# A change to a kernel

A Trainium2 kernel in raw Bass. Each change is traced through the code before it is run; then its result is given, and at the end why.

## The inputs

The reference program's inputs, by name, type and shape:

~~~text
x: float32 [16, 256, 256]
ctx_1024: float32 [16, 256, 256]
mask_BxS2_if1: int32 [16, 256]
L0_attn_w_qkv: float32 [768, 256]
L0_attn_w_proj: float32 [256, 256]
L0_attn_q_norm_w: float32 [16]
L0_attn_k_norm_w: float32 [16]
L0_xattn_Wq: float32 [256, 256]
L0_xattn_Wk: float32 [256, 256]
L0_xattn_Wv: float32 [256, 256]
L0_xattn_Wo: float32 [256, 256]
L0_ffn_routing_token: float32 [256]
L0_ffn_gamma_l: float32 [256]
L0_ffn_w1_l: float32 [128, 256]
L0_ffn_b1_l: float32 [128]
L0_ffn_w2_l: float32 [256, 128]
L0_ffn_b2_l: float32 [256]
L0_ffn_gamma_h: float32 [256]
L0_ffn_w1_h: float32 [1024, 256]
L0_ffn_b1_h: float32 [1024]
L0_ffn_w2_h: float32 [256, 1024]
L0_ffn_b2_h: float32 [256]
~~~

## The kernel

This version passes the check below. Parts that the changes do not touch are left out, as marked.

~~~python
from contextlib import ExitStack
import numpy as np
import concourse.bass as bass
from concourse import mybir
B, T, D, H = 16, 256, 256, 16
HD = D // H
P = 128
TT = T // P
C = D // P
HC = P // HD
TERMS_Q = (0, 0, 0, 1, 1, 2)
TERMS_K = (0, 1, 2, 0, 1, 0)
# ... lines 13 to 17 left out
VW = 32
HG = 4
NG = H // HG
FCH = 9
LIGHT = FCH - 1
BIG = -1e30
NORM_EPS, LN_EPS = 1e-6, 1e-5
def build(nc, io):
    f32, bf16, i32 = mybir.dt.float32, mybir.dt.bfloat16, mybir.dt.int32
    ALU, ACT, AX = mybir.AluOpType, mybir.ActivationFunctionType, mybir.AxisListType
    ctx = ExitStack()
    with ctx:
        def sb(name, shape, dt=f32):
            return ctx.enter_context(nc.sbuf_tensor(name, shape, dt))
        def sem(name):
            return ctx.enter_context(nc.semaphore(name))
        wqk1 = sb("wqk1", [P, C, 2 * D]); wv1 = sb("wv1", [P, C, D]); wo1 = sb("wo1", [P, C, D])
        wq2 = sb("wq2", [P, C, D]); wk2 = sb("wk2", [P, C, D]); wv2 = sb("wv2", [P, C, D])
        wo2 = sb("wo2", [P, C, D])
        w1 = sb("w1", [P, C, FCH * P]); w2 = sb("w2", [P, FCH, D])
        b1 = sb("b1", [P, FCH]); b2 = sb("b2", [P, 2, D]); b2sum = sb("b2sum", [P, D])
        gam = sb("gam", [P, 2, C])
        cs = sb("cs", [P, TT, 2, HD // 2])
# ... lines 41 to 58 stand in the diff
        half_ = sb("half_", [P, TT, 2 * H])
        nat = [None] + [[sb(f"nat{a}{s}", [P, 3, C * T], bf16) for s in "qk"] for a in (1, 2)]
        rest = [None] + [[sb(f"rest{a}{s}", [P, C * T]) for s in "qk"] for a in (1, 2)]
        stk = [None] + [[sb(f"stk{a}{s}", [K_ALL, H, T], bf16) for s in "qk"] for a in (1, 2)]
        va = [None] + [sb(f"va{a}", [P, TT, H, VW]) for a in (1, 2)]
# ... lines 64 to 66 left out
        mp = [None] + [sb(f"mp{a}", [P, TT, 3, H], bf16) for a in (1, 2)]
        mT = [None] + [sb(f"mT{a}", [3 * H, T], bf16) for a in (1, 2)]
        pr = sb("pr", [P, 2 * HG, 3 * P])
        oT = [None] + [sb(f"oT{a}", [P, NG, T]) for a in (1, 2)]
        rden = [None] + [sb(f"rden{a}", [P, TT, H]) for a in (1, 2)]
        on = [None] + [sb(f"on{a}", [P, TT, D]) for a in (1, 2)]
        onT = [None] + [sb(f"onT{a}", [P, C, T]) for a in (1, 2)]
        g = sb("g", [P, FCH, T])
        nd = [None] + [[nc.dram_tensor(f"nd{a}{s}", [3, C, P, T], bf16) for s in "qk"] for a in (1, 2)]
        md = [None] + [nc.dram_tensor(f"md{a}", [3, H * T], bf16) for a in (1, 2)]
        kb = nc.dram_tensor("kb", [B, T], bf16)
# ... lines 78 to 83 stand in the diff
        s_kb = sem("keybias_stored"); s_pool = sem("pool_step")
        s_xT = sem("xT_loaded"); s_ctxT = sem("ctxT_loaded"); s_x0 = sem("x0_loaded")
        s_qk1 = sem("qk1_ready"); s_sq = sem("squares_ready"); s_ss = sem("dve_ss"); s_rr = sem("rr_ready"); s_ms = sem("meansq_ready")
        s_qn = sem("qn_ready"); s_rot = sem("pool_rot"); s_rope = sem("rope_ready")
        s_v = two("v_ready"); s_va = two("va_ready")
        s_nat = two("nat_ready"); s_hi = two("hi_ready"); s_rest = two("dve_rest"); s_mid = two("dve_mid")
# ... lines 90 to 92 left out
        s_st = two("scoresT_ready"); s_exp = two("exp_ready"); s_prob = two("probs_ready")
        s_pv = two("out_ready"); s_oT = two("outT_copied"); s_ott = two("outtok_ready")
        s_rd = two("dve_rden"); s_on = two("on_ready"); s_ont = two("onT_ready"); s_onT = two("onT_copied")
        s_o = [None, sem("proj1_ready"), sem("proj2_ready"), sem("ffn_ready")]
        s_y = [None] + [sem(f"dve_y{a}") for a in (1, 2, 3)]
        s_bn = [None] + [sem(f"dve_bn{a}") for a in (1, 2, 3)]
        s_mv = [None] + [sem(f"dve_mv{a}") for a in (1, 2, 3)]
        s_rs = [None] + [sem(f"dve_rs{a}") for a in (1, 2, 3)]
        s_ve = [None] + [sem(f"var{a}_ready") for a in (1, 2, 3)]
# ... lines 102 to 108 stand in the diff
                return
            eng.wait_ge(s, value)
        def wait_apart(eng, *waits):
            waits = [(s, v if isinstance(v, int) else eng.to_reg(v)) for s, v in waits]
# ... lines 113 to 126 stand in the diff
            def load(dst, src, s):
                sp.dma_start(dst, src).then_inc(s, 16)
            load(maski[:, :], io["mask"], s_kb)
# ... lines 130 to 159 left out
            def maxima(a, b):
                wait_apart(sp, (s_mT[a], b + 1))
                wait_apart(sp, (s_ml[a], 16 * b))
                load(md[a].ap().rearrange("p (h t) -> (p h) t", h=H), mT[a][:, :], s_md[a])
                wait_apart(sp, (s_md[a], 16 * (b + 1)))
                load(stk[a][0][ROW_MAX:ROW_MAX + 3, :, :], md[a].ap().rearrange("p (h t) -> p h t", h=H), s_ml[a])
            def tokens(dram, b):
                return dram[bass.ds(b, 1)].rearrange("o (t p) d -> p (o t) d", p=P)
# ... lines 168 to 196 stand in the diff
                    sp.wait_ge(s_nd[a][s], 16 * B)
                sp.wait_ge(s_md[a], 16 * B)
        @block.tensor
        def _(pe):
            def mm(out, lhsT, rhs, start, stop, check=False):
                return nc.tensor.matmul(out, lhsT, rhs, start=start, stop=stop, skip_group_check=check)
            def tok_proj(out, src, t, w, lo, n):
                for c in range(C):
                    last = mm(out, src[:, c, t * P:(t + 1) * P], w[:, c, lo:lo + n], c == 0, c == C - 1)
                return last
            def dim_proj(out, w, lo, src):
                for c in range(C):
                    last = mm(out, w[:, c, lo:lo + P], src[:, c, :], c == 0, c == C - 1)
                return last
            def four_transposes(k, src):
                for c in range(C):
                    for t in range(TT):
# ... lines 214 to 240 stand in the diff
                    last = dim_proj(bank[2][:, c * T:(c + 1) * T], wq2, c * P, x1T)
                last.then_inc(s_nat[2], 1)
# ... lines 243 to 297 stand in the diff
                        h = HG * gr + j
                        out = bank[OT_BANK][VW * j:VW * (j + 1), :]
                        if key == 0:
                            mm(out[:, 0:T], va[a][:, 0, h, :], pr[:, h % (2 * HG), 0:T], True, False, True)
# ... lines 302 to 327 stand in the diff
                    wait(pe, s_y[3], b)
                if t == 0:
                    pe.wait_ge(s_g, FCH * b + j + 1)
                last = mm(bank[FFN_BANK][:, t * D:(t + 1) * D], g[:, j, t * P:(t + 1) * P], w2[:, j, :],
# ... lines 332 to 435 stand in the diff
                    act.wait_ge(s_x[2], TT * b + t + 1)
                    nc.scalar.activation(sq2[:, t, :], xo[2][:, t, :], ACT.Square,
                                         accum_out=ss2[:, t:t + 1]).then_inc(s_ss2, 1)
# ... lines 439 to 461 stand in the diff
                dve.wait_ge(s_mx[a], H * (b + 1))
                V.tensor_copy(nm[a][:, 0, :], mx[a][:, :, 0])
                V.tensor_tensor(nm[a][:, 1, :], mx[a][:, :, 1], mx[a][:, :, 2], ALU.min).then_inc(s_nm[a], 1)
# ... lines 465 to 470 left out
                V.tensor_copy(mp[a][:, :, 1, :], nr[a][:, :, :]).then_inc(s_nm[a], 1)
                dve.wait_ge(s_nm[a], 4 * b + 4)
                V.tensor_tensor(mp[a][:, :, 2, :], nr[a][:, :, :], mp[a][:, :, 1, :], ALU.subtract).then_inc(s_mp[a], 1)
# ... lines 474 to 480 stand in the diff
                V.tensor_copy(oT[a][:, gr, :], bank[OT_BANK][:, 0:T]).then_inc(s_oT[a], 1)
# ... lines 482 to 488 stand in the diff
                    V.tensor_tensor(on[a][:, t, :].rearrange("p (h d) -> p h d", d=HD), o[:, :, 0:HD],
                                    rden[a][:, t, :].rearrange("p (h o) -> p h o", o=1).to_broadcast([P, H, HD]),
                                    ALU.mult).then_inc(s_on[a], 1)
            def layer_norm(a, b, k, resid):
# ... lines 493 to 502 left out
                dve.wait_ge(s_mv[a], TT * (b + 1))
                wait(dve, s_rs[a], b)
                V.tensor_scalar(ve[a][:, :], mv[a][:, :, 1], LN_EPS, None, ALU.add).then_inc(s_ve[a], 1)
# ... lines 506 to 511 stand in the diff
                    wait(dve, s_out, 16 * b)
                for t in range(TT):
                    V.tensor_scalar(xo[a][:, t, :], y[a][:, t, :], mv[a][:, t, 0:1], rstd[a][:, t:t + 1],
                                    ALU.subtract, ALU.mult).then_inc(s_x[a], 1)
            def scale2(b):
                dve.wait_ge(s_ss2, TT * (b + 1))
                wait(dve, s_sc2, b)
                V.tensor_scalar(ssm[:, :], ss2[:, :], 1e-24, None, ALU.max).then_inc(s_ssm, 1)
                dve.wait_ge(s_sc2, b + 1)
# ... lines 521 to 570 stand in the diff
            V.tensor_scalar(maskf[:, :], maskf[:, :], 0.0, None, ALU.is_equal).then_inc(s_setup, 1)
            dve.wait_ge(s_setup, 2)
# ... lines 573 to 585 left out
            for t in range(TT):
                for s in range(2):
                    for half in range(2):
                        d = slice(half * h2, (half + 1) * h2)
                        V.tensor_tensor(ropeC[:, t, s, d], cs[:, t, 0, :], nw[:, s, d], ALU.mult).then_inc(s_setup, 1)
# ... lines 591 to 597 stand in the diff
            h2 = HD // 2
            def power(out, base, done, ready, b):
                pool.wait_ge(ready, b + 1)
# ... lines 601 to 654 stand in the diff
            G.memset(half_[:, :, :], -0.5)
            G.memset(cmask[:, :, :], 0.0).then_inc(s_pool, 1)
            for a in (1, 2):
                G.memset(va[a][:, :, :, :], 0.0).then_inc(s_pool, 1)
            pool.wait_ge(s_pool, 5)
# ... lines 660 to 673 stand in the diff
    import numpy as _np
    import concourse.bacc as _bacc
# ... lines 676 to 678 left out
    half = HD // 2
# ... lines 680 to 694 left out
    feed, io = {}, {}
# ... lines 696 to 698 left out
        io[name] = nc.dram_tensor(f"in_{name}", value.shape, _mybir.dt.from_np(value.dtype), kind="ExternalInput").ap()
# ... lines 700 to 703 left out
~~~

## The check

Each version is built for the chip and then run in the instruction-level simulator with its race detector on. The run must end, and the outputs must be finite and agree with the reference within bounds. A version can fail by a data race, a semaphore race, a deadlock, NaN or inf, wrong values, a read of memory that it has not written, or a refusal by the build. The simulator fills memory that was never written with NaN and refuses most reads of bytes that still belong to an earlier tile. The race detector takes semaphore waits and drains, with what follows from them, as order. Queue order serves between TensorE's matmuls and transposes, except in the row-tile case below; on another engine it does not order a compute instruction's write after an earlier compute instruction's read, whatever the distance. It also counts as data races, when nothing orders them, two engines on one PSUM bank and 32-partition quadrant, reads included; two matmuls from different row tiles of one tiling mode into one bank and quadrant; and two Pool instructions in which different Q7 cores both read or both write the same 16 partitions, the cores being counted from each operand's start partition. A wait on an engine's compute instruction covers its earlier compute instructions. Most reads of SBUF or PSUM bytes last written under another tensor's name are refused, padding included.

## Change 1, to the kernel above

~~~diff
--- before.py
+++ after.py
@@ -41,18 +41,18 @@
         nw = sb("nw", [P, 2, HD])
         ropeC = sb("ropeC", [P, TT, 2, HD]); ropeS = sb("ropeS", [P, TT, 2, HD])
         idf = sb("idf", [P, P]); idb = sb("idb", [P, P], bf16)
-        cmask = sb("cmask", [P, 3, P], bf16)
+        cmask = sb("cmask", [P, 2, P], bf16)
         maski = sb("maski", [B, T], i32); maskf = sb("maskf", [B, T]); maskb = sb("maskb", [B, T], bf16)
         xT = sb("xT", [P, C, T]); ctxT = sb("ctxT", [P, C, T]); x1T = sb("x1T", [P, C, T])
         xnT = sb("xnT", [P, C, T])
-        x0 = sb("x0", [P, TT, D])
+        x0 = sb("x0", [P, TT, D]); x1c = sb("x1c", [P, TT, D])
         y = [None, sb("y1", [P, TT, D]), sb("y2", [P, TT, D]), sb("y3", [P, TT, D])]
         st = [None] + [sb(f"st{a}", [P, TT, 6]) for a in (1, 2, 3)]
         mv = [None] + [sb(f"mv{a}", [P, TT, 2]) for a in (1, 2, 3)]
         rstd = [None] + [sb(f"rstd{a}", [P, TT]) for a in (1, 2, 3)]
         ve = [None] + [sb(f"ve{a}", [P, TT]) for a in (1, 2, 3)]
         xo = [None, sb("x1", [P, TT, D]), sb("x2", [P, TT, D]), sb("x3", [P, TT, D])]
-        sq = sb("sq", [P, TT, 2 * D]); ss = sb("ss", [P, TT, 2 * H]); rr = sb("rr", [P, TT, 2 * H]); ms = sb("ms", [P, TT, 2 * H])
+        sq = sb("sq", [P, TT, 2 * D]); ss = sb("ss", [P, TT, 2 * H]); rr = sb("rr", [P, TT, 2 * H]); ms = sb("ms", [P, TT, 2 * H]); nt = sb("nt", [P, TT, 2 * H])
         qn = sb("qn", [P, TT, 2 * D]); rot = sb("rot", [P, TT, 2 * D]); qr = sb("qr", [P, TT, 2 * D])
         sq2 = sb("sq2", [P, TT, D]); ss2 = sb("ss2", [P, TT]); xn = sb("xn", [P, TT, D])
         x2b = sb("x2b", [P, TT, D]); rr2 = sb("rr2", [P, TT]); ssm = sb("ssm", [P, TT])
@@ -78,6 +78,8 @@
         bank = [ctx.enter_context(nc.psum_tensor(f"bank{i}", [P, 512], f32)) for i in range(8)]
         bankb = [bk[:, :].bitcast(bf16) for bk in bank]
         FFN_BANK, OT_BANK = 7, 6
+        MAX_BANK, TOK_BANK, DIM_BANK, PROJ_BANK = (None, 5, 3), (None, 2, 4), (None, 2, 2), (None, 6, 3)
+        SPLIT_BANK = (None, (4, 5), (2, 3))
         def two(name):
             return [None, sem(name + "1"), sem(name + "2")]
         s_weights = sem("weights_loaded"); s_const = sem("consts_ready"); s_setup = sem("setup_step")
@@ -102,7 +104,7 @@
         s_x = [None] + [sem(f"x{a}_ready") for a in (1, 2, 3)]
         s_x1t = sem("x1T_ready"); s_x1T = sem("x1T_copied")
         s_ss2 = sem("ss2_ready"); s_sc2 = sem("scale2_ready"); s_ssm = sem("ssm_ready"); s_xn = sem("xn_ready")
-        s_xnt = sem("xnT_ready"); s_xnT = sem("xnT_copied"); s_x2b = sem("x2b_ready")
+        s_xnt = sem("xnT_ready"); s_xnT = sem("xnT_copied"); s_x2b = sem("x2b_ready"); s_x1c = sem("x1c_ready"); s_new = sem("dve_newton")
         s_h = sem("hidden_ready"); s_g = sem("gelu_ready"); s_out = sem("out_stored")
         def wait(eng, s, value):
             if isinstance(value, int) and value <= 0:
@@ -113,14 +115,15 @@
             eng.wait_ge(s_const, 1)
             for s, value in waits:
                 wait(eng, s, value)
-        def iterations(eng, step):
-            step(0, True, False, False)
-            step(1, True, True, False)
-            with eng.Fori(2, B - 1) as i:
-                step(i, True, True, True)
-            step(B - 1, True, True, True)
-            step(B, False, True, True)
-            step(B + 1, False, False, True)
+        def live(b):
+            return not isinstance(b, int) or 0 <= b < B
+        def iterations(step, eng):
+            for i in range(-1, 4):
+                step(i)
+            with eng.Fori(4, B - 2) as i:
+                step(i)
+            for i in range(B - 2, B + 3):
+                step(i)
         block = ctx.enter_context(nc.Block())
         @block.sync
         def _(sp):
@@ -168,29 +171,28 @@
             def dims(dram, b):
                 return dram[bass.ds(b, 1)].rearrange("o (c p) t -> p (o c) t", p=P)
             NSTK = [0, 2 * len(TERMS_Q), 2 * len(TERMS_Q) + 1]
-            def step(i, self_, cross, ffn):
-                if self_:
+            def step(i):
+                if live(i):
                     wait_apart(sp, (s_y[1], i))
                     load(x0[:, :, :], tokens(io["x"], i), s_x0)
-                if cross:
+                    maxima(1, i)
+                if live(i - 1):
                     stacks(2, i - 1)
-                if self_:
-                    stacks(1, i)
-                    if not isinstance(i, int) or i + 1 < B:
-                        wait_apart(sp, (s_v[1], i + 1))
-                        load(xT[:, :, :], dims(io["xT"], i + 1), s_xT)
+                if live(i):
                     wait_apart(sp, (s_v[2], i))
                     load(ctxT[:, :, :], dims(io["ctxT"], i), s_ctxT)
-                if cross:
+                if live(i - 3):
+                    wait_apart(sp, (s_x[3], TT * (i - 2)))
+                    load(tokens(io["out"], i - 3), xo[3][:, :, :], s_out)
+                if live(i - 1):
                     maxima(2, i - 1)
-                if self_:
-                    maxima(1, i)
-                if ffn:
-                    b = i - 2
-                    wait_apart(sp, (s_x[3], TT * (b + 1)))
-                    load(tokens(io["out"], b), xo[3][:, :, :], s_out)
+                if live(i + 1):
+                    stacks(1, i + 1)
+                if live(i + 2):
+                    wait_apart(sp, (s_v[1], i + 2))
+                    load(xT[:, :, :], dims(io["xT"], i + 2), s_xT)
             load(xT[:, :, :], dims(io["xT"], 0), s_xT)
-            iterations(sp, step)
+            iterations(step, sp)
             sp.wait_ge(s_out, 16 * B)
             for a in (1, 2):
                 for s in range(2):
@@ -214,27 +216,25 @@
                         last = nc.tensor.transpose(bank[k][:, c * T + t * P:c * T + (t + 1) * P],
                                                    src[:, t, c * P:(c + 1) * P], idf[:, :])
                 return last
-            def qkv1(b):
+            def qk1(b):
                 pe.wait_ge(s_xT, 16 * (b + 1))
                 for t in range(TT):
-                    wait(pe, (s_onT[1], s_y[1])[t], b)
-                    tok_proj(bank[t][:, :], xT, t, wqk1, 0, 2 * D).then_inc(s_qk1, 1)
-                wait(pe, s_on[1], TT * b)
-                for t in range(TT):
-                    last = tok_proj(bank[4][:, t * D:(t + 1) * D], xT, t, wv1, 0, D)
+                    tok_proj(bank[(1, 4)[t]][:, :], xT, t, wqk1, 0, 2 * D).then_inc(s_qk1, 1)
+            def v1(b):
+                for t in range(TT):
+                    last = tok_proj(bank[0][:, t * D:(t + 1) * D], xT, t, wv1, 0, D)
                 last.then_inc(s_v[1], 1)
             def transpose_x1(b):
                 pe.wait_ge(s_x[1], TT * (b + 1))
-                four_transposes(5, xo[1]).then_inc(s_x1t, 1)
-            def qkv2(b, self_):
+                four_transposes(6, xo[1]).then_inc(s_x1t, 1)
+            def qkv2(b):
                 pe.wait_ge(s_ctxT, 16 * (b + 1))
+                wait(pe, s_y[2], b)
                 for c in range(C):
                     last = dim_proj(bank[3][:, c * T:(c + 1) * T], wk2, c * P, ctxT)
                 last.then_inc(s_nat[2], 1)
-                if self_:
-                    pe.wait_ge(s_va[1], b + 2)
-                for t in range(TT):
-                    last = tok_proj(bank[4][:, t * D:(t + 1) * D], ctxT, t, wv2, 0, D)
+                for t in range(TT):
+                    last = tok_proj(bank[0][:, t * D:(t + 1) * D], ctxT, t, wv2, 0, D)
                 last.then_inc(s_v[2], 1)
                 pe.wait_ge(s_x1T, b + 1)
                 for c in range(C):
@@ -243,55 +243,55 @@
             def transpose_xn(b):
                 pe.wait_ge(s_xn, TT * (b + 1))
                 four_transposes(5, xn).then_inc(s_xnt, 1)
-            def hidden(b, j, cross):
+            def hidden(b, j):
                 k = 4 + j % 2
                 if j == 0:
                     pe.wait_ge(s_xnT, b + 1)
-                    if cross:
-                        pe.wait_ge(s_va[2], b + 2)
+                    if live(b + 3):
+                        pe.wait_ge(s_qn, TT * (b + 4))
                 elif j >= 2:
                     pe.wait_ge(s_g, FCH * b + j - 1)
                 dim_proj(bank[k][:, 0:T], w1, j * P, xnT).then_inc(s_h, 1)
-            def transpose_qk1(b, cross):
+            def transpose_qk1(b):
                 pe.wait_ge(s_rope, TT * (b + 1))
-                if cross:
-                    pe.wait_ge(s_rest[2], 2 * b)
+                wait(pe, s_g, FCH * (b - 2))
                 for s in range(2):
-                    four_transposes(2 + s, qr[:, :, s * D:(s + 1) * D]).then_inc(s_nat[1], 1)
-            def scores(a, b, h, cross):
+                    four_transposes(4 + s, qr[:, :, s * D:(s + 1) * D]).then_inc(s_nat[1], 1)
+            def scores(a, b, h):
                 if h == 0:
                     pe.wait_ge(s_stk[a], 16 * (12 if a == 1 else 13) * (b + 1))
-                k = h % 2
+                    pe.wait_ge(s_va[a], b + 1)
+                if h == 1 and a == 2 and live(b + 2):
+                    pe.wait_ge(s_qn, TT * (b + 2) + 1)
                 if h >= 2:
                     pe.wait_ge(s_mx[a], H * b + h - 1)
-                elif a == 1 and cross:
-                    pe.wait_ge(s_mx[2], H * b + h - 1)
+                k = h % 2
                 q, kk = stk[a]
-                mm(bank[k][:, 0:3 * P], idb[:, :], cmask[:, :, :], True, False, True)
+                blocks = bank[k][:, 0:3 * P].rearrange("p (k t) -> p k t", k=3)
+                mm(blocks[:, 0:3:2, :], idb[:, :], cmask[:, :, :], True, False, True)
                 mm(bank[k][:, 0:P], q[0:K_MAX, h, 0:P], kk[0:K_MAX, h, 0:P], False, False, True)
                 mm(bank[k][:, P:3 * P], q[0:K_MAX, h, P:T], kk[0:K_MAX, h, :], False, True, True).then_inc(s_s[a], 1)
-            def transpose_max(a, b, cross, ffn):
-                bank_read = [(s_g, FCH * b)] if a == 2 and ffn else [(s_mT[2], b)] if a == 1 and cross else []
-                wait_apart(pe, (s_mp[a], b + 1), *bank_read)
-                for t in range(TT):
-                    last = nc.tensor.transpose(bankb[5][0:3 * H, t * P:(t + 1) * P], mp[a][:, t, :, :], idb[:, :])
+            def transpose_max(a, b):
+                wait_apart(pe, (s_mp[a], b + 1))
+                for t in range(TT):
+                    last = nc.tensor.transpose(bankb[MAX_BANK[a]][0:3 * H, t * P:(t + 1) * P], mp[a][:, t, :, :], idb[:, :])
                 last.then_inc(s_mt[a], 1)
-            def scores_t(a, b, h, cross):
+            def scores_t(a, b, h):
                 if h == 0:
                     pe.wait_ge(s_ml[a], 16 * (b + 1))
+                    if a == 1:
+                        wait(pe, s_rest[2], 2 * b)
                 k = 2 + h % 2
                 if h >= 2:
                     pe.wait_ge(s_exp[a], H * b + h - 1)
-                elif a == 1 and cross:
-                    pe.wait_ge(s_exp[2], H * b + h - 1)
                 q, kk = stk[a]
                 mm(bank[k][:, 0:T], kk[0:K_ALL, h, 0:P], q[0:K_ALL, h, :], True, True)
                 mm(bank[k][:, T:3 * P], kk[0:K_ALL, h, P:T], q[0:K_ALL, h, P:T], True, True).then_inc(s_st[a], 1)
             def values(a, b, gr):
                 pe.wait_ge(s_prob[a], H * b + HG * (gr + 1))
-                if gr == 0:
-                    pe.wait_ge(s_va[a], b + 1)
-                else:
+                if gr == 0 and a == 2 and live(b + 1):
+                    pe.wait_ge(s_y[1], b + 2)
+                if gr > 0:
                     pe.wait_ge(s_oT[a], NG * b + gr)
                 for key in range(2):
                     for j in range(HG):
@@ -302,26 +302,20 @@
                         else:
                             last = mm(out[:, P:T], va[a][:, 1, h, :], pr[:, h % (2 * HG), T:3 * P], False, True, True)
                 last.then_inc(s_pv[a], 1)
-            def out_tokens(a, b, self_, ffn):
+            def out_tokens(a, b):
                 pe.wait_ge(s_oT[a], NG * (b + 1))
-                if a == 2 and ffn:
-                    pe.wait_ge(s_g, FCH * b)
-                if a == 2 and self_:
-                    pe.wait_ge(s_mT[1], b + 2)
                 for t in range(TT):
                     for gr in range(NG):
-                        last = nc.tensor.transpose(bank[4 + t][:, gr * P:(gr + 1) * P],
+                        last = nc.tensor.transpose(bank[TOK_BANK[a] + t][:, gr * P:(gr + 1) * P],
                                                    oT[a][:, gr, t * P:(t + 1) * P], idf[:, :])
                     last.then_inc(s_ott[a], 1)
             def out_dims(a, b):
                 pe.wait_ge(s_on[a], TT * (b + 1))
-                four_transposes(0, on[a]).then_inc(s_ont[a], 1)
-            def out_proj(a, b, cross):
+                four_transposes(DIM_BANK[a], on[a]).then_inc(s_ont[a], 1)
+            def out_proj(a, b):
                 pe.wait_ge(s_onT[a], b + 1)
-                if a == 1 and cross:
-                    pe.wait_ge(s_y[2], b)
-                for t in range(TT):
-                    last = tok_proj(bank[1][:, t * D:(t + 1) * D], onT[a], t, (None, wo1, wo2)[a], 0, D)
+                for t in range(TT):
+                    last = tok_proj(bank[PROJ_BANK[a]][:, t * D:(t + 1) * D], onT[a], t, (None, wo1, wo2)[a], 0, D)
                 last.then_inc(s_o[a], 1)
             def ffn_out(b, t, j):
                 if t == 0 and j == 0:
@@ -332,104 +326,128 @@
                           j == 0, j == FCH - 1)
                 if t == TT - 1 and j == FCH - 1:
                     last.then_inc(s_o[3], 1)
-            def step(i, self_, cross, ffn):
-                if self_:
-                    qkv1(i)
-                if cross:
-                    transpose_x1(i - 1)
-                    qkv2(i - 1, self_)
-                if ffn:
-                    transpose_xn(i - 2)
+            def phase(heads, others):
+                for h in range(H + 1):
+                    for other in others.get(h, []):
+                        other()
+                    if heads and h < H:
+                        heads(h)
+            def step(i):
+                s, c, f, l = i, i - 1, i - 2, i - 3
+                out2 = {2: [lambda: out_tokens(2, f)], 7: [lambda: out_dims(2, f)],
+                        12: [lambda: out_proj(2, f)]} if live(f) else {}
+                phase((lambda h: scores(1, s, h)) if live(s) else None, out2)
+                if live(s):
+                    transpose_max(1, s)
+                if live(c):
+                    transpose_x1(c)
+                    qkv2(c)
+                if live(i + 1):
+                    qk1(i + 1)
+                others = {}
+                for j in range(FCH):
+                    if live(l):
+                        others.setdefault(2 * j if j < 8 else H - 1, []).append(lambda j=j: ffn_out(l, 1, j))
+                if live(f):
+                    others.setdefault(9, []).append(lambda: transpose_xn(f))
+                if live(s):
+                    for gr in range(NG):
+                        others.setdefault(min(HG * gr + HG + 2, H), []).append(lambda gr=gr: values(1, s, gr))
+                phase((lambda h: scores_t(1, s, h)) if live(s) else None, others)
+                others = {}
+                if live(s):
+                    others = {3: [lambda: out_tokens(1, s)], 7: [lambda: out_dims(1, s)],
+                              11: [lambda: out_proj(1, s)]}
+                if live(f):
                     for j in range(FCH):
-                        hidden(i - 2, j, cross)
-                if self_:
-                    transpose_qk1(i, cross)
-                for a, b, on_ in ((2, i - 1, cross), (1, i, self_)):
-                    if on_:
-                        for h in range(H):
-                            scores(a, b, h, cross)
-                        transpose_max(a, b, cross, ffn)
-                shares = [(t, j) for t in range(TT) for j in range(FCH)] if ffn else []
-                for a, b, on_ in ((2, i - 1, cross), (1, i, self_)):
-                    if on_:
-                        for h in range(H):
-                            scores_t(a, b, h, cross)
-                            if shares and h % 2:
-                                ffn_out(i - 2, *shares.pop(0))
-                            if h % HG == 1 and h > HG:
-                                values(a, b, h // HG - 1)
-                        values(a, b, NG - 1)
-                        if shares:
-                            ffn_out(i - 2, *shares.pop(0))
-                        out_tokens(a, b, self_, ffn)
-                        out_dims(a, b)
-                        out_proj(a, b, cross)
-                while shares:
-                    ffn_out(i - 2, *shares.pop(0))
+                        others.setdefault(1 + 3 * j // 2, []).append(lambda j=j: hidden(f, j))
+                phase((lambda h: scores(2, c, h)) if live(c) else None, others)
+                if live(c):
+                    transpose_max(2, c)
+                if live(i + 1):
+                    transpose_qk1(i + 1)
+                    v1(i + 1)
+                others = {}
+                if live(f):
+                    for j in range(FCH):
+                        others.setdefault(0 if j < 5 else 3 * (j - 5) + 1, []).append(lambda j=j: ffn_out(f, 0, j))
+                if live(c):
+                    for gr in range(NG):
+                        others.setdefault(min(HG * gr + HG + 2, H), []).append(lambda gr=gr: values(2, c, gr))
+                phase((lambda h: scores_t(2, c, h)) if live(c) else None, others)
             pe.wait_ge(s_weights, 16 * N_WEIGHTS)
             pe.wait_ge(s_const, 1)
             pe.wait_ge(s_setup, N_SETUP)
-            iterations(pe, step)
+            iterations(step, pe)
         @block.scalar
         def _(act):
             def copy(out, in_):
                 return nc.scalar.activation(out, in_, ACT.Copy)
-            def step(i, self_, cross, ffn):
-                if self_:
-                    b = i
+            def copy_v(a, b):
+                act.wait_ge(s_v[a], b + 1)
+                wait(act, s_pv[a], NG * b)
+                copy(va[a][:, :, :, 0:HD], bank[0][:, :].rearrange("p (t h d) -> p t h d", t=TT, h=H))\
+                    .then_inc(s_va[a], 1)
+            def copy_dims(dst, k):
+                return copy(dst[:, :, :], bank[k][:, :].rearrange("p (c t) -> p c t", c=C))
+            def copy_out(a, b):
+                act.wait_ge(s_ont[a], b + 1)
+                copy_dims(onT[a], DIM_BANK[a]).then_inc(s_onT[a], 1)
+            def exponentials(a, b, h):
+                act.wait_ge(s_st[a], H * b + h + 1)
+                if h >= 2 * HG:
+                    act.wait_ge(s_pv[a], NG * b + h // HG - 1)
+                else:
+                    if a == 1:
+                        wait(act, s_pv[2], NG * (b - 1) - 1 + h // HG)
+                    elif live(b + 1):
+                        act.wait_ge(s_pv[1], NG * (b + 2) - 1 + h // HG)
+                    else:
+                        act.wait_ge(s_pv[2], NG * b - 1 + h // HG)
+                nc.scalar.activation(pr[:, h % (2 * HG), :], bank[2 + h % 2][:, 0:3 * P], ACT.Exp, scale=HD ** -0.5)\
+                    .then_inc(s_exp[a], 1)
+            def step(i):
+                s, c, f = i, i - 1, i - 2
+                if live(f):
+                    copy_out(2, f)
+                if live(c):
+                    act.wait_ge(s_x1t, c + 1)
+                    wait(act, s_nat[2], 2 * c)
+                    copy_dims(x1T, 6).then_inc(s_x1T, 1)
+                    high_part(2, c, 1, 0)
+                    copy_v(2, c)
+                    high_part(2, c, 0, 1)
+                if live(f):
+                    norms(f)
+                if live(i + 1):
+                    b = i + 1
                     for t in range(TT):
                         act.wait_ge(s_qk1, TT * b + t + 1)
                         wait(act, s_ss, TT * b)
-                        nc.scalar.activation(sq[:, t, :], bank[t][:, :], ACT.Square).then_inc(s_sq, 1)
-                    act.wait_ge(s_v[1], b + 1)
-                    wait(act, s_pv[1], NG * b)
-                    copy(va[1][:, :, :, 0:HD], bank[4][:, :].rearrange("p (t h d) -> p t h d", t=TT, h=H))\
-                        .then_inc(s_va[1], 1)
-                if cross:
-                    b = i - 1
-                    act.wait_ge(s_x1t, b + 1)
-                    wait(act, s_nat[2], 2 * b)
-                    copy(x1T[:, :, :], bank[5][:, :].rearrange("p (c t) -> p c t", c=C))\
-                        .then_inc(s_x1T, 1)
-                    high_part(2, b, 1, 0)
-                    act.wait_ge(s_v[2], b + 1)
-                    wait(act, s_pv[2], NG * b)
-                    copy(va[2][:, :, :, 0:HD], bank[4][:, :].rearrange("p (t h d) -> p t h d", t=TT, h=H))\
-                        .then_inc(s_va[2], 1)
-                    high_part(2, b, 0, 1)
-                if ffn:
-                    b = i - 2
-                    act.wait_ge(s_xnt, b + 1)
-                    wait(act, s_h, FCH * b)
-                    copy(xnT[:, :, :], bank[5][:, :].rearrange("p (c t) -> p c t", c=C))\
-                        .then_inc(s_xnT, 1)
-                    for j in range(FCH):
-                        act.wait_ge(s_h, FCH * b + j + 1)
+                        nc.scalar.activation(sq[:, t, :], bank[(1, 4)[t]][:, :], ACT.Square).then_inc(s_sq, 1)
+                for h in range(H):
+                    if h == 11 and live(f):
+                        act.wait_ge(s_xnt, f + 1)
+                        wait(act, s_h, FCH * f)
+                        copy_dims(xnT, 5).then_inc(s_xnT, 1)
+                    if live(s):
+                        exponentials(1, s, h)
+                for j in range(FCH):
+                    if live(f):
+                        act.wait_ge(s_h, FCH * f + j + 1)
                         if j == 0:
-                            wait(act, s_o[3], b)
+                            wait(act, s_o[3], f)
                         nc.scalar.activation(g[:, j, :], bank[4 + j % 2][:, 0:T], ACT.Gelu, bias=b1[:, j:j + 1])\
                             .then_inc(s_g, 1)
-                if self_:
-                    for s in range(2):
-                        high_part(1, i, s, s)
-                for a, b, on_ in ((2, i - 1, cross), (1, i, self_)):
-                    if on_:
-                        for h in range(H):
-                            act.wait_ge(s_st[a], H * b + h + 1)
-                            slot = h % (2 * HG)
-                            if h >= 2 * HG:
-                                act.wait_ge(s_pv[a], NG * b + h // HG - 1)
-                            else:
-                                wait(act, s_pv[3 - a], NG * i - 1 + h // HG)
-                            nc.scalar.activation(pr[:, slot, :], bank[2 + h % 2][:, 0:3 * P], ACT.Exp, scale=HD ** -0.5)\
-                                .then_inc(s_exp[a], 1)
-                            if a == 1 and cross and h == HG + 1:
-                                norms(i - 1)
-                        act.wait_ge(s_ont[a], b + 1)
-                        copy(onT[a][:, :, :], bank[0][:, :].rearrange("p (c t) -> p c t", c=C))\
-                            .then_inc(s_onT[a], 1)
-                        if a == 2 and not self_:
-                            norms(b)
+                    if j == 4 and live(s):
+                        copy_out(1, s)
+                if live(i + 1):
+                    high_part(1, i + 1, 0, 0)
+                    high_part(1, i + 1, 1, 1)
+                    copy_v(1, i + 1)
+                if live(c):
+                    for h in range(H):
+                        exponentials(2, c, h)
             def norms(b):
                 wait(act, s_ssm, b)
                 for t in range(TT):
@@ -439,23 +457,25 @@
             def high_part(a, b, s, nth):
                 act.wait_ge(s_nat[a], 2 * b + nth + 1)
                 wait(act, s_nd[a][s], 16 * b)
-                copy(nat[a][s][:, 0, :], bank[2 + s][:, :]).then_inc(s_hi[a], 1)
+                copy(nat[a][s][:, 0, :], bank[SPLIT_BANK[a][s]][:, :]).then_inc(s_hi[a], 1)
             act.wait_ge(s_weights, 16 * N_WEIGHTS)
-            iterations(act, step)
+            iterations(step, act)
         @block.vector
         def _(dve):
             V = nc.vector
             def split(a, b, s, nth):
                 dve.wait_ge(s_hi[a], 2 * b + nth + 1)
                 n = nat[a][s]
-                V.tensor_tensor(rest[a][s][:, :], bank[2 + s][:, :], n[:, 0, :], ALU.subtract)\
+                V.tensor_tensor(rest[a][s][:, :], bank[SPLIT_BANK[a][s]][:, :], n[:, 0, :], ALU.subtract)\
                     .then_inc(s_rest[a], 1)
                 dve.wait_ge(s_rest[a], 2 * b + nth + 1)
                 V.tensor_copy(n[:, 1, :], rest[a][s][:, :]).then_inc(s_mid[a], 1)
                 dve.wait_ge(s_mid[a], 2 * b + nth + 1)
                 V.tensor_tensor(n[:, 2, :], rest[a][s][:, :], n[:, 1, :], ALU.subtract).then_inc(s_split[a], 1)
-            def maxima(a, b):
+            def maxima(a, b, between):
                 for h in range(H):
+                    if h in between:
+                        between[h]()
                     dve.wait_ge(s_s[a], H * b + h + 1)
                     V.tensor_reduce(mx[a][:, h, :], bank[h % 2][:, 0:3 * P].rearrange("p (k t) -> p k t", k=3),
                                     AX.X, ALU.max, negate=True).then_inc(s_mx[a], 1)
@@ -474,7 +494,7 @@
             def max_t(a, b):
                 dve.wait_ge(s_mt[a], b + 1)
                 wait(dve, s_md[a], 16 * b)
-                V.tensor_copy(mT[a][:, :], bankb[5][0:3 * H, 0:T]).then_inc(s_mT[a], 1)
+                V.tensor_copy(mT[a][:, :], bankb[MAX_BANK[a]][0:3 * H, 0:T]).then_inc(s_mT[a], 1)
             def out_t(a, b, gr):
                 dve.wait_ge(s_pv[a], NG * b + gr + 1)
                 wait(dve, s_ott[a], TT * b)
@@ -482,7 +502,7 @@
             def normalise_heads(a, b):
                 for t in range(TT):
                     dve.wait_ge(s_ott[a], TT * b + t + 1)
-                    o = bank[4 + t][:, :].rearrange("p (h w) -> p h w", w=VW)
+                    o = bank[TOK_BANK[a] + t][:, :].rearrange("p (h w) -> p h w", w=VW)
                     V.reciprocal(rden[a][:, t, :], o[:, :, HD]).then_inc(s_rd[a], 1)
                     dve.wait_ge(s_rd[a], TT * b + t + 1)
                     wait(dve, s_ont[a], b)
@@ -506,6 +526,7 @@
                 dve.wait_ge(s_rs[a], b + 1)
                 if a == 1:
                     wait(dve, s_x1t, b)
+                    wait(dve, s_x1c, b)
                 elif a == 2:
                     wait(dve, s_x2b, b)
                 else:
@@ -521,50 +542,74 @@
                 wait(dve, s_xnt, b)
                 for t in range(TT):
                     V.tensor_scalar(xn[:, t, :], xo[2][:, t, :], rr2[:, t:t + 1], None, ALU.mult).then_inc(s_xn, 1)
-            def step(i, self_, cross, ffn):
-                if self_:
-                    b = i
-                    for t in range(TT):
-                        dve.wait_ge(s_sq, TT * b + t + 1)
-                        V.tensor_reduce(ss[:, t, :], sq[:, t, :].rearrange("p (h d) -> p h d", d=HD), AX.X, ALU.add)\
-                            .then_inc(s_ss, 1)
-                    dve.wait_ge(s_ss, TT * (b + 1))
-                    wait(dve, s_rr, b)
-                    V.tensor_scalar(ms[:, :, :], ss[:, :, :], 1.0 / HD, NORM_EPS, ALU.mult, ALU.add).then_inc(s_ms, 1)
-                    dve.wait_ge(s_rr, b + 1)
-                    for t in range(TT):
-                        wait(dve, s_rope, TT * b)
-                        V.tensor_tensor(qn[:, t, :].rearrange("p (h d) -> p h d", d=HD),
-                                        bank[t][:, :].rearrange("p (h d) -> p h d", d=HD),
-                                        rr[:, t, :].rearrange("p (h o) -> p h o", o=1).to_broadcast([P, 2 * H, HD]),
-                                        ALU.mult).then_inc(s_qn, 1)
-                if cross:
-                    split(2, i - 1, 1, 0)
-                    split(2, i - 1, 0, 1)
-                if self_:
-                    split(1, i, 0, 0)
-                    split(1, i, 1, 1)
-                for a, b, on_ in ((2, i - 1, cross), (1, i, self_)):
-                    if on_:
-                        maxima(a, b)
-                        max_t(a, b)
-                for a, b, on_ in ((2, i - 1, cross), (1, i, self_)):
-                    if on_:
-                        for gr in range(NG):
-                            out_t(a, b, gr)
-                            if a == 1 and cross and gr == 1:
-                                scale2(i - 1)
-                        normalise_heads(a, b)
-                        if a == 1:
-                            dve.wait_ge(s_x0, 16 * (b + 1))
-                            layer_norm(1, b, 1, x0)
-                        else:
-                            layer_norm(2, b, 1, xo[1])
-                            if not self_:
-                                scale2(b)
-                if ffn:
-                    dve.wait_ge(s_x2b, i - 2 + 1)
-                    layer_norm(3, i - 2, FFN_BANK, x2b)
+            def scaled_qk(b):
+                for t in range(TT):
+                    dve.wait_ge(s_sq, TT * b + t + 1)
+                    V.tensor_reduce(ss[:, t, :], sq[:, t, :].rearrange("p (h d) -> p h d", d=HD), AX.X, ALU.add)\
+                        .then_inc(s_ss, 1)
+                dve.wait_ge(s_ss, TT * (b + 1))
+                n = NEWTON * b
+                V.tensor_scalar(ms[:, :, :], ss[:, :, :], 1.0 / HD, NORM_EPS, ALU.mult, ALU.add).then_inc(s_new, 1)
+                dve.wait_ge(s_new, n + 1)
+                V.tensor_scalar(nt[:, :, :].bitcast(i32), ms[:, :, :].bitcast(i32), 1, None, ALU.logical_shift_right)\
+                    .then_inc(s_new, 1)
+                dve.wait_ge(s_new, n + 2)
+                V.tensor_scalar(rr[:, :, :].bitcast(i32), nt[:, :, :].bitcast(i32), -1.0, float(0x5F3759DF),
+                                ALU.mult, ALU.add).then_inc(s_new, 1)
+                for k in range(3):
+                    dve.wait_ge(s_new, n + 3 * k + 3)
+                    V.tensor_tensor(nt[:, :, :], rr[:, :, :], rr[:, :, :], ALU.mult).then_inc(s_new, 1)
+                    dve.wait_ge(s_new, n + 3 * k + 4)
+                    V.scalar_tensor_tensor(out=nt[:, :, :], in0=ms[:, :, :], scalar=-0.5, in1=nt[:, :, :],
+                                           op0=ALU.mult, op1=ALU.mult).then_inc(s_new, 1)
+                    dve.wait_ge(s_new, n + 3 * k + 5)
+                    V.scalar_tensor_tensor(out=rr[:, :, :], in0=nt[:, :, :], scalar=1.5, in1=rr[:, :, :],
+                                           op0=ALU.add, op1=ALU.mult).then_inc(s_new, 1)
+                dve.wait_ge(s_new, n + NEWTON)
+                for t in range(TT):
+                    wait(dve, s_rope, TT * b)
+                    V.tensor_tensor(qn[:, t, :].rearrange("p (h d) -> p h d", d=HD),
+                                    bank[(1, 4)[t]][:, :].rearrange("p (h d) -> p h d", d=HD),
+                                    rr[:, t, :].rearrange("p (h o) -> p h o", o=1).to_broadcast([P, 2 * H, HD]),
+                                    ALU.mult).then_inc(s_qn, 1)
+            def step(i):
+                s, c, f, l = i, i - 1, i - 2, i - 3
+                if live(s):
+                    maxima(1, s, {2: lambda: normalise_heads(2, f)} if live(f) else {})
+                    max_t(1, s)
+                elif live(f):
+                    normalise_heads(2, f)
+                if live(f):
+                    dve.wait_ge(s_x1c, f + 1)
+                    layer_norm(2, f, PROJ_BANK[2], x1c)
+                if live(c):
+                    split(2, c, 1, 0)
+                if live(f):
+                    scale2(f)
+                if live(c):
+                    split(2, c, 0, 1)
+                if live(i + 1):
+                    scaled_qk(i + 1)
+                if live(s):
+                    for gr in range(NG):
+                        out_t(1, s, gr)
+                if live(l):
+                    dve.wait_ge(s_x2b, l + 1)
+                    layer_norm(3, l, FFN_BANK, x2b)
+                if live(c):
+                    maxima(2, c, {3: lambda: normalise_heads(1, s)} if live(s) else {})
+                    max_t(2, c)
+                elif live(s):
+                    normalise_heads(1, s)
+                if live(i + 1):
+                    split(1, i + 1, 0, 0)
+                    split(1, i + 1, 1, 1)
+                if live(s):
+                    dve.wait_ge(s_x0, 16 * (s + 1))
+                    layer_norm(1, s, PROJ_BANK[1], x0)
+                if live(c):
+                    for gr in range(NG):
+                        out_t(2, c, gr)
             dve.wait_ge(s_kb, 16)
             V.tensor_copy(maskf[:, :], maski[:, :]).then_inc(s_setup, 1)
             dve.wait_ge(s_setup, 1)
@@ -591,7 +636,7 @@
                     V.scalar_tensor_tensor(out=ropeS[:, t, s, 0:h2], in0=cs[:, t, 1, :], scalar=-1.0,
                                            in1=nw[:, s, h2:HD], op0=ALU.mult, op1=ALU.mult).then_inc(s_setup, 1)
                     V.tensor_tensor(ropeS[:, t, s, h2:HD], cs[:, t, 1, :], nw[:, s, 0:h2], ALU.mult).then_inc(s_setup, 1)
-            iterations(dve, step)
+            iterations(step, dve)
         @block.gpsimd
         def _(pool):
             G = nc.gpsimd
@@ -601,54 +646,55 @@
                 w = out.shape[-1]
                 G.tensor_tensor(out, base, half_[:, 0, 0:w] if len(out.shape) == 2 else half_[:, :, :], ALU.pow)\
                     .then_inc(done, 1)
-            def step(i, self_, cross, ffn):
-                if self_:
-                    b = i
-                    wait(pool, s_qn, TT * b)
-                    power(rr[:, :, :], ms[:, :, :], s_rr, s_ms, b)
-                    for t in range(TT):
-                        n = TT * b + t
-                        pool.wait_ge(s_qn, n + 1)
-                        wait(pool, s_nat[1], 2 * b)
-                        four = "p (s h f d) -> p s h f d"
-                        qv = qn[:, t, :].rearrange(four, s=2, h=H, f=2)
-                        rv = rot[:, t, :].rearrange(four, s=2, h=H, f=2)
-                        for s in range(2):
-                            G.tensor_tensor(qr[:, t, s * D:(s + 1) * D].rearrange("p (h d) -> p h d", d=HD),
-                                            qn[:, t, s * D:(s + 1) * D].rearrange("p (h d) -> p h d", d=HD),
-                                            ropeC[:, t, s:s + 1, :].to_broadcast([P, H, HD]), ALU.mult)
-                            for half in range(2):
-                                last = G.tensor_tensor(rv[:, s, :, half, :], qv[:, s, :, 1 - half, :],
-                                                       ropeS[:, t, s:s + 1, half * h2:(half + 1) * h2]
-                                                       .to_broadcast([P, H, h2]), ALU.mult)
-                        last.then_inc(s_rot, 1)
-                        pool.wait_ge(s_rot, n + 1)
-                        G.tensor_tensor(qr[:, t, :], qr[:, t, :], rot[:, t, :], ALU.add).then_inc(s_rope, 1)
-                if ffn:
-                    b = i - 2
-                    pool.wait_ge(s_x[2], TT * (b + 1))
-                    wait(pool, s_y[3], b)
+            def rotate(b):
+                for t in range(TT):
+                    n = TT * b + t
+                    pool.wait_ge(s_qn, n + 1)
+                    wait(pool, s_nat[1], 2 * b)
+                    four = "p (s h f d) -> p s h f d"
+                    qv = qn[:, t, :].rearrange(four, s=2, h=H, f=2)
+                    rv = rot[:, t, :].rearrange(four, s=2, h=H, f=2)
+                    for s in range(2):
+                        G.tensor_tensor(qr[:, t, s * D:(s + 1) * D].rearrange("p (h d) -> p h d", d=HD),
+                                        qn[:, t, s * D:(s + 1) * D].rearrange("p (h d) -> p h d", d=HD),
+                                        ropeC[:, t, s:s + 1, :].to_broadcast([P, H, HD]), ALU.mult)
+                        for half in range(2):
+                            last = G.tensor_tensor(rv[:, s, :, half, :], qv[:, s, :, 1 - half, :],
+                                                   ropeS[:, t, s:s + 1, half * h2:(half + 1) * h2]
+                                                   .to_broadcast([P, H, h2]), ALU.mult)
+                    last.then_inc(s_rot, 1)
+                    pool.wait_ge(s_rot, n + 1)
+                    G.tensor_tensor(qr[:, t, :], qr[:, t, :], rot[:, t, :], ALU.add).then_inc(s_rope, 1)
+            def mask_probs(a, b):
+                for h in range(H):
+                    wait_apart(pool, (s_exp[a], H * b + h + 1))
+                    slot = pr[:, h % (2 * HG), :].rearrange("p (k t) -> p k t", t=P)[:, 0:3:2, :]
+                    G.affine_select(out=slot, in_=slot, compare_op=ALU.is_ge, fill=0.0, base=0,
+                                    pattern=[[0, 2], [1, P]], channel_multiplier=-1).then_inc(s_prob[a], 1)
+            def step(i):
+                s, c, f, l = i, i - 1, i - 2, i - 3
+                if live(f):
+                    power(rstd[2][:, :], ve[2][:, :], s_rs[2], s_ve[2], f)
+                    power(rr2[:, :], ssm[:, :], s_sc2, s_ssm, f)
+                if live(c):
+                    wait_apart(pool, (s_x[1], TT * (c + 1)), (s_y[2], c))
+                    G.tensor_copy(x1c[:, :, :], xo[1][:, :, :]).then_inc(s_x1c, 1)
+                if live(s):
+                    mask_probs(1, s)
+                if live(l):
+                    power(rstd[3][:, :], ve[3][:, :], s_rs[3], s_ve[3], l)
+                if live(i + 1):
+                    rotate(i + 1)
+                if live(f):
+                    pool.wait_ge(s_x[2], TT * (f + 1))
+                    wait(pool, s_y[3], f)
                     G.tensor_tensor(x2b[:, :, :], xo[2][:, :, :],
                                     b2sum[:, :].rearrange("p (o d) -> p o d", o=1).to_broadcast([P, TT, D]),
                                     ALU.add).then_inc(s_x2b, 1)
-                for a, b, on_ in ((2, i - 1, cross), (1, i, self_)):
-                    if on_:
-                        for h in range(H):
-                            wait_apart(pool, (s_exp[a], H * b + h + 1))
-                            slot = pr[:, h % (2 * HG), :].rearrange("p (k t) -> p k t", t=P)[:, 0:3:2, :]
-                            G.affine_select(out=slot, in_=slot, compare_op=ALU.is_ge, fill=0.0, base=0,
-                                            pattern=[[0, 2], [1, P]], channel_multiplier=-1).then_inc(s_prob[a], 1)
-                            if a == 1 and cross and h == HG - 1:
-                                power(rstd[2][:, :], ve[2][:, :], s_rs[2], s_ve[2], i - 1)
-                            if a == 1 and cross and h == 3 * HG - 1:
-                                power(rr2[:, :], ssm[:, :], s_sc2, s_ssm, i - 1)
-                        if a == 2 and not self_:
-                            power(rstd[2][:, :], ve[2][:, :], s_rs[2], s_ve[2], i - 1)
-                            power(rr2[:, :], ssm[:, :], s_sc2, s_ssm, i - 1)
-                        if a == 1:
-                            power(rstd[1][:, :], ve[1][:, :], s_rs[1], s_ve[1], i)
-                if ffn:
-                    power(rstd[3][:, :], ve[3][:, :], s_rs[3], s_ve[3], i - 2)
+                if live(s):
+                    power(rstd[1][:, :], ve[1][:, :], s_rs[1], s_ve[1], s)
+                if live(c):
+                    mask_probs(2, c)
             n = 0
             for m in (idf, idb):
                 G.memset(m[:, :], 0.0).then_inc(s_pool, 1)
@@ -660,14 +706,15 @@
             for m in (idf, idb):
                 G.affine_select(out=m[:, :], in_=m[:, :], compare_op=ALU.not_equal, fill=1.0, base=0,
                                 pattern=[[-1, P]], channel_multiplier=1)
-            diag = cmask[:, 0:3:2, :]
+            diag = cmask[:, :, :]
             G.affine_select(out=diag, in_=diag, compare_op=ALU.is_ge, fill=BIG, base=0,
                             pattern=[[0, 2], [-1, P]], channel_multiplier=1)
             for a in (1, 2):
                 last = G.memset(va[a][:, :, :, HD:HD + 1], 1.0)
             last.then_inc(s_const, 1)
             pool.wait_ge(s_setup, N_SETUP)
-            iterations(pool, step)
+            iterations(step, pool)
+NEWTON = 3 + 3 * 3
 N_WEIGHTS = 17
 N_SETUP = 3 + 5 + 4 + 1 + TT * 2 * 4
 def kernel(**inputs):
~~~

### Trace

1. The hunks in order.
 - SBUF: `cmask` shrinks to [P,2,P]; `x1c` (2 KiB a partition) and `nt` (256 B) are new.
 - Bank tables: MAX 5/3, TOK 2/4, DIM 2/2, PROJ 6/3, SPLIT (4,5)/(2,3).
 - Semaphores `s_x1c`, `s_new`; `live`; `iterations(step, eng)` runs -1..3, a loop 4..13, then 14..18.
 - SP order: maxima(1,i), stacks(2,i-1), ctxT, out(i-3), maxima(2,i-1), stacks(1,i+1), xT(i+2).
 - PE: `qkv1` split into `qk1` (banks 1,4) and `v1` (bank 0); four interleaved phases; waits moved.
 - ACT and DVE reordered; rsqrt of q/k moved from Pool to Newton steps on DVE; `x1c` copied on Pool.
 - `diag` covers all of `cmask`; `NEWTON` = 12.

 Below, s=i, c=i-1, f=i-2, l=i-3.

2. The mask matmul. It writes `blocks[:, 0:3:2, :]` with start True, two 128-column blocks. Is block 1 left with stale bits? The Trainium skill's PSUM page says a first matmul clears the bits of the whole 2 KiB bank on the quadrants written. The third matmul, start False, therefore overwrites block 1 and adds on block 2. `cmask` is memset entirely, then selected over both blocks. The values match the old zero block.

3. Newton, b=0: `s_new` goes 1 (ms), 2 (shift), 3 (seed); the k loop waits 3,4,5, then 6,7,8, then 9,10,11; the last wait is 12 = NEWTON. For b=1, n=12. Each read follows a wait on its writer. The seed is fp32 arithmetic on an integer near 1.6e9, rounded to steps of at most 128; that only disturbs a guess of a few per cent. Three passes of r(1.5-0.5·m·r²) converge to fp32 size. `nt` is written before it is read. Next batch's `rr` write follows the old `qn` reads, since DVE has since waited on its own `s_rest`, and such a wait covers earlier instructions.

4. Banks 4 and 5, middle step i=6. Order of writers: out_tokens(2,4); transpose_max(1,6) on 5; qk1(7) t=1 on 4; transpose_xn(4) on 5; hidden(4); transpose_qk1(7).
 - out_tokens after transpose_qk1(6): scores(1,6,0) waited for `s_stk[1]`, loaded after the splits that read both banks.
 - transpose_max: `s_mp` follows normalise_heads(2,4), which sits at h=2 of the same maxima.
 - qk1 on bank 4: out_dims(2,4) had waited `s_on`.
 - transpose_xn: scores_t(1,6,0) waited `s_ml`, hence max_t had read bank 5.
 - hidden j=0 waits `s_xnT` and `s_qn` ≥ 2·8=16, all of qn(7); squares come before that.
 - transpose_qk1(7) waits `s_g` ≥ 9·5=45, gelu through batch 4.
 - At i=16 and 17 no split protects out_tokens, but ffn_out(f,0,8) of the previous step waited for the last gelu.

5. Banks 2 and 3, i=6: out_dims(2,4) on 2 and out_proj(2,4) on 3 follow values(2,4,3), which waited for every exp. qkv2(5) waits `s_y[2]` ≥ 5 before bank 3, and out_proj's `s_onT` wait clears bank 2. scores_t(1,6,0) waits `s_rest[2]` ≥ 12, both splits of batch 5. out_tokens(1,6) follows the last values; out_dims and transpose_max(2,5) follow `s_on`. scores_t(2,5,0) waits `s_ml[2]`, and out_proj(1,6) had waited `s_onT`. No gap.

6. Banks 0, 1 and 6. scores(a,b,0) waits `s_va[a]`, so v has left bank 0. scores(2,5,1) waits `s_qn` ≥ 2·7+1=15, qn(7) t=0, so bank 1 is read. qk1 and v1 each follow a transpose_max that waited for all maxima. Bank 6: transpose_x1(5) follows `s_oT` of out_tokens(2,4); values(1,6,0) follows `s_x1T` in qkv2; out_proj(1,6) follows all `s_oT`; values(2,5,0) waits `s_y[1]` ≥ 7, batch 6 read. At i=16, `live(b+1)` is false and `s_x1T` already covers it.

7. `pr` slots. exponentials(2,c,0) wait `s_pv[1]` ≥ 4(s+1)-1, groups 0..2 of batch s done; h=4..7 need all four. exponentials(1,s) wait `s_pv[2]` at 4(s-1)-1+h//4, which is values(2,f). For s=1 the value is at most 0 and skipped: does values(1,0) still read? ACT's copy_v(1,1) waited `s_pv[1]` ≥ 4. Covered.

8. `x1c` and x1. Pool waits `s_x[1]` and `s_y[2]` ≥ c, so layer_norm(2,f) has read the old copy; `s_x1c` ≥ f+1 guards its first read. layer_norm(1) waits `s_x1t` and `s_x1c` before rewriting x1. x2b(f) waits `s_y[3]` ≥ f. `x1c` is fully written under its own name.

9. Deadlock by queue order. ACT opens with copy_out(2,f): PE reaches out_dims at h=7, and needs DVE normalise at h=2, whose out_tokens precede scores h=2. Pool's rr2(f) needs scale2, which needs ACT norms(f), after high_part(2,c); that needs PE qkv2, which needs only `s_y[2]` from DVE before it. transpose_xn at h=9 precedes the xnT copy at h=11, and scores_t h=13 is the first to need that exp. copy_out(1,s) follows gelu 4; hidden 4 is appended after out_dims at h=7, and hidden 7 after out_proj at h=11, so no circle. layer_norm(3,l) needs ffn_out(l,1,8) at h=15 of phase B. values(2,c,0) needs layer_norm(1,s), placed before out_t(2,c). exp(2,c,8) needs values group 0, issued at h=6.

10. SP: maxima(1,i) needs only stk[1] of the preceding step; stacks(2,i-1) follows the splits; out(l) needs DVE after out_t(1,s), unlocked by maxima(1); stacks(1,i+1) needs transpose_qk1, ahead of phase D. xT(i+2) waits `s_v[1]` ≥ i+2. The stacks body is left out, so its own waits are not judged.

11. Edges. i=-1 runs only qk1(0), v1(0), rotate, split and stacks(1,0), with nonpositive waits skipped. i=0 and i=16,17 take the `elif` normalise branches. The symbolic range 4..13 keeps i-3 ≥ 1 and i+2 ≤ 15. i=18 finishes batch 15: ffn_out(15,1), rstd3, store.

12. Legality: Pool's copy is SBUF to SBUF; Newton is on SBUF; no instruction reads two PSUM inputs. Growth is 2 KiB net, small.

13. Weighing. No order is missing in the printed lines. The riskiest new access is hidden(f,0) on bank 4 just after qk1(i+1), closed by `pe.wait_ge(s_qn, TT * (b + 4))`. Left over are the omitted stacks waits under the new SP order and the builder's view of the integer seed. The forecast is a pass.

Verdict before the run: it passes the check (chance of passing: 84 in 100).

### Result

The version passed the check.

## Why change 1 passed

A near version deadlocked:

~~~text
DeadlockException: Deadlock detected!
simulate(): machine quiescent with 69 timeline(s) still parked — deadlock:
  core 0 I-2902: parked on SemWait { wait: SyncWait { sync_type: semaphore, id: 108, ant_name: Some("qk1_ready"), wait_mode: sem_ge_imm, wait_value: Some(1), wait_reg: None }, receive_overhead_ns: 8 }
  core 0 I-3975: parked on SemWait { wait: SyncWait { sync_type: semaphore, id: 109, ant_name: Some("squares_ready"), wait_mode: sem_ge_imm, wait_value: Some(1), wait_reg: None }, receive_overhead_ns: 7 }
[cut]
~~~

From that version to this one:

~~~diff
--- before.py
+++ after.py
@@ -121,7 +121,7 @@
             for i in range(-1, 4):
                 step(i)
-            with eng.Fori(4, B - 1) as i:
+            with eng.Fori(4, B - 2) as i:
                 step(i)
-            for i in range(B - 1, B + 3):
+            for i in range(B - 2, B + 3):
                 step(i)
         block = ctx.enter_context(nc.Block())
@@ -192,4 +192,6 @@
                     wait_apart(sp, (s_v[1], i + 2))
                     load(xT[:, :, :], dims(io["xT"], i + 2), s_xT)
+            load(xT[:, :, :], dims(io["xT"], 0), s_xT)
+            iterations(step, sp)
             sp.wait_ge(s_out, 16 * B)
             for a in (1, 2):
~~~

In the near version `iterations(step, sp)` and the first `load(xT[:, :, :], dims(io["xT"], 0), s_xT)` are missing, so the sync queue issues no activation load at all. Its `step` function still stands, but nothing calls it. The other hunk only moves the end of the symbolic loop from i=14 to i=13: at a symbolic 14, `live(i + 2)` would let sync load xT(16), past the last batch. It cannot bear on waits for 1 at i=-1.

PE then waits in qk1(0) at `pe.wait_ge(s_xT, 16 * (b + 1))`, which needs 16 and never gets it. The message names two results: I-2902 parked on `qk1_ready` ≥ 1, which is ACT's `act.wait_ge(s_qk1, ...)`, and I-3975 on `squares_ready` ≥ 1, which is DVE's `dve.wait_ge(s_sq, ...)`. The part printed does not show the PE wait, so that link is likely rather than shown.

In the passing version both lines stand before `sp.wait_ge(s_out, 16 * B)`. The first load must lie outside `step`: at i=-1 the sync step loads xT(1) only after `s_v[1]` ≥ 1, which depends on batch 0. The rule comes from the code: a wait needs an increment that some queue issues. With it met, the printed waits on banks, `pr` and `x1c` order each reuse, and the run completed.

The trace in hindsight. The forecast was right. Step 10 walked the sync queue and came nearest to the deciding lines, yet no step named the first xT load or the call that runs the sync steps.

Step 10, "needs only stk[1] of the preceding step": PE sets out_tokens(2,f) among those scores, and its `s_oT` wait hangs on maxima(2,f)'s load too; scores also waits `s_va[1]`.

Step 9, qkv2 "needs only `s_y[2]` from DVE before it": in queue order PE also passes transpose_max(1,s), which waits `s_mp[1]`, and transpose_x1(c), which waits `s_x[1]`, and both come from DVE. DVE issues both before `s_y[2]`, so the step's conclusion stands.

Step 11, "runs only qk1(0), v1(0), rotate, split and stacks(1,0)": it also runs transpose_qk1(0), scaled_qk(0), ACT's squares and copies, and the load of xT(1).

Steps 4 and 10 lean on the omitted stacks body, steps 5, 6 and 8 on the omitted layer_norm lines. The pass settles the omitted waits and the integer seed in the simulator; the chip was not run.

To carry over. When a queue's schedule is rewritten, check that each engine still calls its step driver and that the load priming the first wait stands outside the loop, ahead of any load that depends on batch 0.
